# A change to a kernel

A Trainium2 kernel in raw Bass. Each change is traced through the code before it is run; then its result is given, and at the end why.

## The reference

~~~python
import numpy as np
import jax
import jax.numpy as jnp
def _softmax(x, axis=-1):
    return jax.nn.softmax(x, axis=axis)
def _gelu(x):
    return jax.nn.gelu(x, approximate=True)
def _silu(x):
    return jax.nn.silu(x)
def _sigmoid(x):
    return jax.nn.sigmoid(x)
def _layernorm(x, axis=-1, eps=1e-05):
    m = jnp.mean(x, axis=axis, keepdims=True)
    v = jnp.var(x, axis=axis, keepdims=True)
    return (x - m) / jnp.sqrt(v + eps)
def _scatter_add(tgt, idx, src, axis=0):
    return tgt.at[idx].add(src)
def _segment_sum(src, seg, n):
    return jax.ops.segment_sum(src, seg, n)
kernel_name = 'mk_gnn_ffn_d1_gnn_r32_56d0f5'
def setup_inputs(seed: int=0):
    np.random.seed(seed)
    _w = jnp.asarray
    def _rec_inputs():
        import jax
        import jax.numpy as jnp
        _gk = jax.random.key(seed)
        x = -0.0002117 + 1 * jax.random.normal(jax.random.fold_in(_gk, 1), (3125, 256), jnp.float32)
        _s = jax.random.randint(jax.random.fold_in(_gk, 2), (25000,), 0, 3125, jnp.int32)
        _d = jax.random.randint(jax.random.fold_in(_gk, 3), (25000,), 0, 3125, jnp.int32)
        _loop = jnp.arange(3125, dtype=jnp.int32)
        src = jnp.concatenate([_s, _d, _loop])
        dst = jnp.concatenate([_d, _s, _loop])
        _o = jnp.argsort(dst, stable=True)
        src = src[_o]
        dst = dst[_o]
        return (x, src, dst)
    x, src, dst = _rec_inputs()
    def _L0_gnn_setup():
        import jax, jax.numpy as jnp
        import numpy as np
        N_NODES = 3125
        N_EDGES = 50000
        NFEAT, NHID, NCLASS = (256, 512, 256)
        def _init_params(key):
            ks = jax.random.split(key, 8)
            s = 0.02
            p = {'W1a': jax.random.normal(ks[0], (NFEAT, NHID), jnp.float32) * s, 'b1a': jnp.zeros((NHID,), jnp.float32), 'W1b': jax.random.normal(ks[1], (NHID, NHID), jnp.float32) * s, 'b1b': jnp.zeros((NHID,), jnp.float32), 'W2a': jax.random.normal(ks[2], (NHID, NHID), jnp.float32) * s, 'b2a': jnp.zeros((NHID,), jnp.float32), 'W2b': jax.random.normal(ks[3], (NHID, NCLASS), jnp.float32) * s, 'b2b': jnp.zeros((NCLASS,), jnp.float32), 'eps1': jnp.zeros((), jnp.float32), 'eps2': jnp.zeros((), jnp.float32)}
            return p
        def _gin_agg(h, src, dst, eps, n_nodes):
            agg = jax.ops.segment_sum(h[src], dst, num_segments=n_nodes)
            return (1.0 + eps) * h + agg
        key = jax.random.key(seed)
        kx, ke, kp = jax.random.split(key, 3)
        x = jax.random.normal(kx, (N_NODES, NFEAT), jnp.float32)
        edge_index = jax.random.randint(ke, (2, N_EDGES), 0, N_NODES, jnp.int64)
        inp = {'x': x, 'edge_index': edge_index}
        inp.update(_init_params(kp))
        return inp
    _L0_gnn_all = _L0_gnn_setup()
    _L0_gnn_in = {k: v for k, v in _L0_gnn_all.items() if k in ('W1a', 'b1a', 'W1b', 'b1b', 'W2a', 'b2a', 'W2b', 'b2b', 'eps1', 'eps2')}
    del _L0_gnn_all
    def _L0_ffn_setup():
        import jax, jax.numpy as jnp
        import numpy as np
        B, S, D, E, H, K = (4, 128, 256, 8, 512, 2)
        key = jax.random.key(seed)
        ks = jax.random.split(key, 6)
        x = jax.random.normal(ks[0], (B, S, D), jnp.float32)
        Wg = jax.random.normal(ks[1], (D, E), jnp.float32) * 0.02
        bg = jnp.zeros((E,), jnp.float32)
        W1 = jax.random.normal(ks[2], (E, D, H), jnp.float32) * 0.02
        b1 = jnp.zeros((E, H), jnp.float32)
        W2 = jax.random.normal(ks[3], (E, H, D), jnp.float32) * 0.02
        b2 = jnp.zeros((E, D), jnp.float32)
        return {'x': x, 'Wg': Wg, 'bg': bg, 'W1': W1, 'b1': b1, 'W2': W2, 'b2': b2}
    _L0_ffn_all = _L0_ffn_setup()
    _L0_ffn_in = {k: v for k, v in _L0_ffn_all.items() if k in ('Wg', 'bg', 'W1', 'b1', 'W2', 'b2')}
    del _L0_ffn_all
    return {'x': x, 'src': src, 'dst': dst, 'L0_gnn_W1a': _L0_gnn_in['W1a'], 'L0_gnn_b1a': _L0_gnn_in['b1a'], 'L0_gnn_W1b': _L0_gnn_in['W1b'], 'L0_gnn_b1b': _L0_gnn_in['b1b'], 'L0_gnn_W2a': _L0_gnn_in['W2a'], 'L0_gnn_b2a': _L0_gnn_in['b2a'], 'L0_gnn_W2b': _L0_gnn_in['W2b'], 'L0_gnn_b2b': _L0_gnn_in['b2b'], 'L0_gnn_eps1': _L0_gnn_in['eps1'], 'L0_gnn_eps2': _L0_gnn_in['eps2'], 'L0_ffn_Wg': _L0_ffn_in['Wg'], 'L0_ffn_bg': _L0_ffn_in['bg'], 'L0_ffn_W1': _L0_ffn_in['W1'], 'L0_ffn_b1': _L0_ffn_in['b1'], 'L0_ffn_W2': _L0_ffn_in['W2'], 'L0_ffn_b2': _L0_ffn_in['b2']}
def reference(x, src, dst, L0_gnn_W1a, L0_gnn_b1a, L0_gnn_W1b, L0_gnn_b1b, L0_gnn_W2a, L0_gnn_b2a, L0_gnn_W2b, L0_gnn_b2b, L0_gnn_eps1, L0_gnn_eps2, L0_ffn_Wg, L0_ffn_bg, L0_ffn_W1, L0_ffn_b1, L0_ffn_W2, L0_ffn_b2):
    import jax
    import jax.numpy as jnp
    def _L0_gnn_ref(x, edge_index, W1a, b1a, W1b, b1b, W2a, b2a, W2b, b2b, eps1, eps2):
        import jax, jax.numpy as jnp
        import numpy as np
        N_NODES = 3125
        N_EDGES = 50000
        NFEAT, NHID, NCLASS = (256, 512, 256)
        def _init_params(key):
            ks = jax.random.split(key, 8)
            s = 0.02
            p = {'W1a': jax.random.normal(ks[0], (NFEAT, NHID), jnp.float32) * s, 'b1a': jnp.zeros((NHID,), jnp.float32), 'W1b': jax.random.normal(ks[1], (NHID, NHID), jnp.float32) * s, 'b1b': jnp.zeros((NHID,), jnp.float32), 'W2a': jax.random.normal(ks[2], (NHID, NHID), jnp.float32) * s, 'b2a': jnp.zeros((NHID,), jnp.float32), 'W2b': jax.random.normal(ks[3], (NHID, NCLASS), jnp.float32) * s, 'b2b': jnp.zeros((NCLASS,), jnp.float32), 'eps1': jnp.zeros((), jnp.float32), 'eps2': jnp.zeros((), jnp.float32)}
            return p
        def _gin_agg(h, src, dst, eps, n_nodes):
            agg = jax.ops.segment_sum(h[src], dst, num_segments=n_nodes)
            return (1.0 + eps) * h + agg
        src, dst = (edge_index[0], edge_index[1])
        n = x.shape[0]
        h = _gin_agg(x, src, dst, eps1, n)
        h = jax.nn.relu(h @ W1a + b1a)
        h = jax.nn.relu(h @ W1b + b1b)
        h = _gin_agg(h, src, dst, eps2, n)
        h = jax.nn.relu(h @ W2a + b2a)
        out = h @ W2b + b2b
        return out
    def _L0_ffn_ref(x, Wg, bg, W1, b1, W2, b2):
        import jax, jax.numpy as jnp
        import numpy as np
        B, S, D, E, H, K = (4, 128, 256, 8, 512, 2)
        Bv, Sv, Dv = x.shape
        gate_scores = x @ Wg + bg
        _, idx = jax.lax.top_k(gate_scores, K)
        mask = jax.nn.one_hot(idx, E, dtype=x.dtype).sum(axis=-2)
        xf = x.reshape(-1, Dv)
        mf = mask.reshape(-1, E)
        h = jax.nn.gelu(jnp.einsum('td,edh->teh', xf, W1) + b1[None], approximate=False)
        y = jnp.einsum('teh,ehd->ted', h, W2) + b2[None]
        out = jnp.einsum('ted,te->td', y, mf)
        return out.reshape(Bv, Sv, Dv)
    edge_index = jnp.stack([src, dst])
    x = x + _L0_gnn_ref(_layernorm(x, axis=-1), edge_index, L0_gnn_W1a, L0_gnn_b1a, L0_gnn_W1b, L0_gnn_b1b, L0_gnn_W2a, L0_gnn_b2a, L0_gnn_W2b, L0_gnn_b2b, L0_gnn_eps1, L0_gnn_eps2)
    x = x + _L0_ffn_ref(_layernorm(x, axis=-1)[None], L0_ffn_Wg, L0_ffn_bg, L0_ffn_W1, L0_ffn_b1, L0_ffn_W2, L0_ffn_b2)[0]
    return x
_drawn_inputs = setup_inputs
def setup_inputs(seed=0):
    import zlib
    import numpy as np
    out = dict(_drawn_inputs(seed))
    spreads = {'L0_gnn_b1a': (0.0, 0.1),
     'L0_gnn_b1b': (0.0, 0.1),
     'L0_gnn_b2a': (0.0, 0.1),
     'L0_gnn_b2b': (0.0, 0.1),
     'L0_ffn_bg': (0.0, 0.1),
     'L0_ffn_b1': (0.0, 0.282),
     'L0_ffn_b2': (0.0, 0.1)}
    factors = {}
    for name, (base, spread) in spreads.items():
        noise = np.random.default_rng([zlib.crc32(name.encode()), seed]).standard_normal(out[name].shape)
        drawn = base * np.exp(spread * noise) if base else spread * noise
        out[name] = jnp.asarray(drawn.astype(out[name].dtype))
    for name, factor in factors.items():
        out[name] = (out[name] * factor).astype(out[name].dtype)
    return out
~~~

## The kernel

This version passes the check below. Parts that the changes do not touch are left out, as marked.

~~~python
from contextlib import ExitStack
import concourse.bass as bass
from concourse import mybir
F32 = mybir.dt.float32
F32R = mybir.dt.float32r
F16 = mybir.dt.float16
I32 = mybir.dt.int32
U8 = mybir.dt.uint8
ALU = mybir.AluOpType
ACT = mybir.ActivationFunctionType
AX_X = mybir.AxisListType.X
ds = bass.ds
P = 128
LN_EPS = 1e-5
DT = 16
NB = 8
IG = 7
SG = 5
BW = 4
UB = 3
def gnn_moe_kernel(nc, x, src, dst, W1a, b1a, W1b, b1b, W2a, b2a, W2b, b2b, eps1, eps2,
                   Wg, bg, W1, b1, W2, b2, out):
    N, D = x.shape
    H = W1a.shape[1]
    E = Wg.shape[1]
    EDGES = src.shape[0]
    TILES = -(-N // P)
    FULL = N // P
    TAIL = N - FULL * P
    NP = TILES * P
    KD, KH = D // P, H // P
    CHUNKS = -(-EDGES // P)
    CFULL = EDGES // P
    CTAIL = EDGES - CFULL * P
    CB = -(-CHUNKS // P)
    CLAST = CHUNKS - (CB - 1) * P
    ATILES = NP // DT
    ITEMS = CHUNKS + ATILES - 1
    IGROUPS = -(-ITEMS // (2 * IG)) * 2
    IPAD = IGROUPS * IG
    MC = TILES * DT
    SW = 2 * P
    STRIPS = -(-NP // SW)
    SLAST = NP - (STRIPS - 1) * SW
    BLKS = -(-TILES // BW)
    QG = TILES // SG
    DIRECT = 13
    BLOCKS = -(-(2 * N + E * (P - 1)) // (P * UB)) * UB
    RB = TILES + 1
    BTURNS = BLOCKS // UB
    BTURNS_MIN = -(-2 * N // (P * UB))
    RW = D + 2
    GT = 5
# ... lines 54 to 57 left out
    with ExitStack() as ctx:
        def sb(name, shape, dt=F32):
            return ctx.enter_context(nc.sbuf_tensor(name, shape, dt))
        def at(off, name, shape, dt=F32):
            off = -(-off // 32) * 32
            with ExitStack() as s_:
                if off:
                    s_.enter_context(nc.sbuf_tensor(f"{name}_below", [P, off], U8))
                return s_.enter_context(nc.sbuf_tensor(name, shape, dt))
        def S(name):
            return ctx.enter_context(nc.semaphore(name))
        a_d = nc.dram_tensor("a_d", [STRIPS, P, TILES, SW], F32).ap()
        g_d = nc.dram_tensor("g_d", [TILES, P, 2 * H], F32).ap()
        rows_d = nc.dram_tensor("rows_d", [(E * RB + 1) * P, RW], F32).ap()
        y_d = nc.dram_tensor("y_d", [2 * NP + BLOCKS * P, D], F32).ap()
# ... lines 73 to 83 left out
        before = sb("before", [P, P])
# ... lines 85 to 104 left out
        XPO = DIRECT * 2 * H * 4
        RING = XPO + TILES * 2 * D * 4
        Z3 = RING + 3 * 2 * SG * SW * 4
        X2 = Z3 + 38912
        assert TILES * 2 * H * 4 <= RING
        o = 0
        pick_m = at(o, "pick_m", [P, 2, IG, MC], F16)
        o += 2 * IG * MC * 2
        pick_s = at(o, "pick_s", [P, 2, P, IG], F16)
        o += 2 * IG * P * 2
        edge_k, edge_h, edge_l = (at(o + k * CB * P * 2, f"edge_{c}", [P, CB, P], F16) for k, c in enumerate("khl"))
        o += 3 * CB * P * 2
        from_c = at(o, "from_c", [P, CB, IPAD], F16)
        o += CB * IPAD * 2
        in_c = at(o, "in_c", [P, CB, IPAD], F16)
        o += CB * IPAD * 2
        begun = at(o, "begun", [P, CB, ATILES], F16)
        o += CB * ATILES * 2
        item_h = at(o, "item_h", [P, IPAD], F16)
        o += IPAD * 2 + 16
        col_h = at(o, "col_h", [P, MC], F16)
        o += MC * 2
        col_g = at(o, "col_g", [P, P, IG], F16)
        o += P * IG * 2
        ones_h = at(o, "ones_h", [P, 2], F16)
        zero = at(o + 32, "zero", [P, 1])
        o += 64
        item_neg = at(o, "item_neg", [P, IPAD])
        o += IPAD * 4
        key_part, key = (at(o + k * IPAD * 4, n, [P, IPAD]) for k, n in enumerate(("key_part", "key")))
        o += 2 * IPAD * 4
        src_low = at(o, "src_low", [P, IPAD], F16)
        o += IPAD * 2 + 16
        assert IPAD * 4 % 32 == 0 and o <= XPO
        o = X2 - 18432
        edge_s, edge_d, e1, e2, e3 = (at(o + k * CB * P * 4, n, [P, CB, P], I32)
                                      for k, n in enumerate(("edge_s", "edge_d", "e1", "e2", "e3")))
        o += 5 * CB * P * 4
        next_d = at(o, "next_d", [P, CB], I32)
# ... lines 144 to 208 left out
        psum = ctx.enter_context(nc.psum_tensor("psum", [P, 8 * 512], F32))
        bank = [psum[:, i * 512:(i + 1) * 512] for i in range(8)]
        NWEIGHTS = 13
        edges_in, pad_made, x_in, weights_in, consts = (
            S("edges_in"), S("pad_made"), S("x_in"), S("weights_in"), S("consts"))
        spans_made, cols_made, cols_read, counted, tables_made = (
            S("spans_made"), S("cols_made"), S("cols_read"), S("counted"), S("tables_made"))
        onehots, items_done, bank_free, evac = S("onehots"), S("items_done"), S("bank_free"), S("evac")
# ... lines 217 to 241 left out
        CP = [P] * (CB - 1) + [CLAST]
        def tiles_of(b):
            return range(b * BW, min(b * BW + BW, TILES))
        def width(b):
            return len(tiles_of(b)) * P
        def group_of(L, b, q):
            return (L * BLKS + b) * QG + q
        def after(L, b):
            return (L, b + 1) if b + 1 < BLKS else (L + 1, 0)
        def diag_of(b, q):
            return [t for t in tiles_of(b) if t // SG == q]
# ... lines 253 to 258 left out
        def strips_of(b):
            return range(2 * b, min(2 * b + 2, STRIPS))
        def staged_slot(t):
            return t - DIRECT if DIRECT <= t < FULL else None
        def middle_turns(engine):
            engine.wait_ge(blocks_made, 1)
            return engine.value_load(turns_i[0:1, 0:1], min_val=BTURNS_MIN - 2, max_val=BTURNS - 2)
        block = ctx.enter_context(nc.Block())
        @block.sync
        def _(sp):
# ... lines 269 to 278 left out
            with nc.allow_non_contiguous_dma(reason="biases as columns, one scalar for all partitions"):
                loads = [
# ... lines 281 to 290 left out
                    (b1b_c[:, :], b1b.rearrange("(k p) -> p k", p=P)),
                    (b2b_all[:, :], b2b.rearrange("(a n) -> a n", a=1).to_broadcast([P, D])),
                    (bg_all[:, :], bg.rearrange("(a n) -> a n", a=1).to_broadcast([P, E])),
                ]
                assert len(loads) == NWEIGHTS
                for to, of in loads:
                    sp.dma_start(to, of).then_inc(weights_in, 16)
            sp.wait_ge(consts, 18)
            sp.dma_start(rows_d[E * RB * P:(E * RB + 1) * P, :], fill[:, :]).then_inc(fill_put, 16)
            def load_group(L, b, q):
                g = group_of(L, b, q)
                if g >= 3:
                    sp.wait_ge(ring_used, g - 2)
                if q == 0:
                    for s in strips_of(b):
                        sp.wait_ge(strip_put[s], 16)
                if width(b) == BW * P:
                    sp.dma_start(ring[:, g % 3, :, :, :].bitcast(F32),
                                 a_d[2 * b:2 * b + 2, :, q * SG:q * SG + SG, :].rearrange("u p s d -> p u s d")).then_inc(ring_in[g % 3], 16)
                else:
                    sp.dma_start(ring[:, g % 3, 0, :, 0:P].bitcast(F32), a_d[2 * b, :, q * SG:q * SG + SG, 0:P]).then_inc(ring_in[g % 3], 16)
            for s in range(STRIPS):
                sp.wait_ge(evac, min((s + 1) * (SW // DT), ATILES) // 2)
                w = SW if s < STRIPS - 1 else SLAST
                sp.dma_start(a_d[s, :, :, 0:w], strip[:, s % 2, :, 0:w].bitcast(F32)).then_inc(strip_put[s], 16)
# ... lines 316 to 338 left out
            sp.dma_start(b2_all[:, :, :].rearrange("p e d -> p (e d)"),
                         b2.rearrange("e d -> (e d)").rearrange("(a n) -> a n", a=1).to_broadcast([P, E * D])).then_inc(bias2_in, 16)
            def load_block(m, c):
                u = c % UB
                pos = sp.value_load(block_pos_i[0:1, ds(m * UB + c, 1)], min_val=0, max_val=E * RB)
                if c >= UB:
                    sp.wait_ge(bx_turned, m * UB + (c + 1 - UB))
                    sp.wait_ge(dest_made, m * UB + (c + 1 - UB))
                sp.dma_start(xb[:, u, :], rows_d.rearrange("(b p) r -> b p r", p=P)[ds(pos, 1), :, :]
                             .rearrange("b p r -> (b p) r")).then_inc(block_in[u], 16)
            sp.wait_ge(ends_made, 1)
            for e in range(E):
                end = sp.value_load(ends_i[0:1, e:e + 1], min_val=e * RB * P, max_val=e * RB * P + N)
                sp.dma_start(rows_d[ds(end, P), :], fill[:, :]).then_inc(fill_put, 16)
            middle = middle_turns(sp)
            for k in range(2):
# ... lines 355 to 374 left out
        def _(pool):
# ... lines 376 to 379 left out
            pool.memset(xp_f[:, FULL, 1, :], 0.0).then_inc(pad_made, 1)
            pool.iota(chunk_id[:, :], [[P, CB]], base=0, channel_multiplier=1, **f32).then_inc(consts, 1)
            pool.iota(item_h[:, :], [[1, IPAD]], base=0, channel_multiplier=0, **f32).then_inc(consts, 1)
            pool.memset(ones_h[:, :], 1.0).then_inc(consts, 1)
            pool.memset(zero[:, :], 0.0).then_inc(consts, 1)
            pool.iota(item_neg[:, :], [[-512, IPAD]], base=0, channel_multiplier=0, **f32).then_inc(consts, 1)
            pool.iota(item_row[0:1, :], [[1, IPAD]], base=1, channel_multiplier=0, **f32).then_inc(consts, 1)
            pool.iota(col_h[:, :], [[1, MC]], base=0, channel_multiplier=0, **f32).then_inc(consts, 1)
            pool.memset(ones[:, :], 1.0).then_inc(consts, 1)
            pool.memset(ident[:, :], 0.0).then_inc(consts, 1)
            pool.iota(expert_id[:, :, :], [[0, BW], [1, E]], base=0, channel_multiplier=0, **f32).then_inc(consts, 1)
            pool.iota(block_row[:, :], [[P, BLOCKS]], base=0, channel_multiplier=0, **f32).then_inc(consts, 1)
            pool.iota(row_of[:, :], [[1, 1]], base=0, channel_multiplier=1, **f32).then_inc(consts, 1)
            pool.iota(region[:, :], [[RB * P, E]], base=0, channel_multiplier=0, **f32).then_inc(consts, 1)
            pool.memset(fill[:, 0:D], 0.0).then_inc(consts, 1)
            pool.iota(fill[:, D:D + 1], [[1, 1]], base=NP, channel_multiplier=1, **f32).then_inc(consts, 1)
            pool.memset(fill[:, D + 1:D + 2], -1.0).then_inc(consts, 1)
            pool.wait_ge(consts, 16)
            pool.affine_select(out=ident[:, :], in_=ident[:, :], compare_op=ALU.not_equal, fill=1.0,
                               base=0, pattern=[[-1, P]], channel_multiplier=1).then_inc(consts, 1)
            pool.affine_select(out=before[:, :], in_=ones[:, :], compare_op=ALU.is_gt, fill=0.0,
                               base=0, pattern=[[1, P]], channel_multiplier=-1).then_inc(consts, 1)
            pool.iota(col_g[:, :, :], [[1, P], [0, IG]], base=0, channel_multiplier=0, **f32).then_inc(consts, 1)
            def split_x(t):
                pool.wait_ge(xn_hi, t + 1)
                pool.tensor_tensor(xp[:, t, 1, :], xp_f[:, t, 1, :], xp[:, t, 0, :].bitcast(F32), ALU.subtract).then_inc(xp_made, 1)
            for t in range(TILES):
                split_x(t)
            for t in range(DIRECT, FULL):
# ... lines 409 to 414 left out
            pool.tensor_tensor(xs[:, :, :], xs[:, :, :],
                               b2b_all[:, :].rearrange("p (t d) -> p t d", t=1).to_broadcast([P, TILES, D]),
                               ALU.add).then_inc(xs_biased, 1)
            for b in range(BLKS):
# ... lines 419 to 421 left out
                else:
                    pool.wait_ge(ring_used, group_of(1, 0, 0))
                pool.iota(rows[:, k, 0:n, D:D + 1], [[P, n], [0, 1]], base=b * BW * P, channel_multiplier=1, **f32).then_inc(rows_id, 1)
                pool.wait_ge(rows_id, b + 1)
                pool.wait_ge(slots_made, b + 1)
                for j, t in enumerate(tiles_of(b)):
                    r = P if t < FULL else TAIL
                    for c in range(2):
                        pool.indirect_dma_start(rows_d[:, :], bass.IndirectOffsetOnAxis(slot_i[0:r, c, t:t + 1], 0),
                                                rows[0:r, k, j, :], None).then_inc(scattered[k], 16)
            middle = middle_turns(pool)
            with pool.Fori(0, middle + 2) as n:
                for u in range(UB):
                    pool.wait_ge(by_out, n * UB + (u + 1))
                    pool.nop(nofuse=True)
                    pool.indirect_dma_start(y_d[:, :], bass.IndirectOffsetOnAxis(dest_i[:, u:u + 1], 0),
                                            yb[:, u, :], None).then_inc(block_put[u], 16)
        @block.scalar
        def _(act):
# ... lines 441 to 448 left out
            act.wait_ge(cols_made, 3)
            act.copy(src_low[:, :], psum[:, 2048:2048 + IPAD]).then_inc(cols_read, 1)
            act.wait_ge(var_made, 1)
            act.activation(ln[:, 1, :], ln[:, 0, :], ACT.Sqrt).then_inc(root_made, 1)
            end_of = [act.alloc_register(f"end_of{k}") for k in range(4)]
            end = act.alloc_register("end")
            def pair(p):
                return psum[:, (p % 4) * 1024:(p % 4) * 1024 + 1024].rearrange("p (t c) -> p t c", t=2)[:, :, 0:MC]
            def clear(p):
                act.copy(pair(p), zero[:, :].rearrange("p (a b) -> p a b", a=1).to_broadcast([P, 2, MC])).then_inc(bank_free, 1)
            def norm(t):
                act.activation(xp_f[:, t, 1, :], xp_f[:, t, 1, :], ACT.Identity,
                               bias=ln[:, 5, t:t + 1], scale=ln[:, 4, t:t + 1]).then_inc(xn_made, 1)
            def round_x(t):
                act.wait_ge(xn_made, t + 1)
                act.copy(xp[:, t, 0, :], xp_f[:, t, 1, :]).then_inc(xn_hi, 1)
            act.wait_ge(tables_made, 2)
            act.wait_ge(cols_read, 2)
            for p in range(NB // 2):
                clear(p)
# ... lines 469 to 486 left out
            def take_sums(b):
                act.wait_ge(ring_used, group_of(0, b, QG))
                for f in range(KD):
                    act.copy(aT[:, f, 0:width(b)], bank[(b % 2) * KD + f][:, 0:width(b)]).then_inc(aT_out, 1)
            def relus(b, sem, to, bias, done):
                for m in range(KH):
                    act.wait_ge(sem, b * KH + m + 1)
                    act.activation(to[:, m, 0:width(b)], bank[4 + m][:, 0:width(b)], ACT.Relu, bias=bias[:, m:m + 1]).then_inc(done, 1)
            def round_g(b):
                for j, t in enumerate(tiles_of(b)):
                    act.wait_ge(down, t + 1)
                    n = staged_slot(t)
                    if n is None:
                        act.copy(gp[:, t, 0, :], bank[4 + j]).then_inc(g_hi, 1)
                    else:
                        if n >= 2:
                            act.wait_ge(g_put[n % 2], 16 * (n // 2))
                        act.copy(g_st[:, n % 2, 0, :], bank[4 + j]).then_inc(g_hi, 1)
# ... lines 505 to 510 left out
            def residual(b):
                act.wait_ge(ring_used, group_of(1, b, QG))
                if b:
                    act.wait_ge(w2b_done, b * BW)
                for f in range(KH):
                    act.activation(a2T[:, f, 0:width(b)], bank[(b % 2) * 4 + f][:, 0:width(b)], ACT.Relu,
                                   bias=b2a_c[:, f:f + 1]).then_inc(a2T_out, 1)
            def root(b):
                act.wait_ge(x2_var, b + 1)
                act.activation(ln[:, 1, b * BW:b * BW + len(tiles_of(b))], ln[:, 0, b * BW:b * BW + len(tiles_of(b))],
                               ACT.Sqrt).then_inc(x2_root, 1)
            def take_turned(b):
                n = len(tiles_of(b))
                act.wait_ge(xn2_turned, b + 1)
                for h in range(0, n, 2):
                    k = min(2, n - h)
                    act.copy(gT[:, h:h + k, :, :].rearrange("p j k n -> p (j k n)"),
                             bank[(b % 2) * 4 + 2 + h // 2][:, 0:k * D]).then_inc(xn2_out, 1)
# ... lines 529 to 532 left out
            def take_x(m, c):
                act.wait_ge(bx_turned, m * UB + (c + 1))
                act.copy(xbT[:, :, :], bank[3][:, 0:KD * P].rearrange("p (k n) -> p k n", k=KD)).then_inc(bx_out, 1)
            def gelu(m, c):
                u = c % UB
                e = act.value_load(block_expert_i[0:1, ds(m * UB + c, 1)], min_val=0, max_val=E - 1)
                act.wait_ge(bh, m * UB + (c + 1))
                if c >= UB:
                    act.wait_ge(by, m * UB + (c + 1 - UB))
                act.nop(nofuse=True)
                for k in range(KH):
                    act.activation(hbT[u][:, k, :], bank[u][:, k * P:k * P + P], ACT.Gelu,
                                   bias=b1_c[:, ds(e, 1), k:k + 1].rearrange("p e k -> p (e k)")).then_inc(bg_out, 1)
            middle = middle_turns(act)
            take_x(0, 0)
# ... lines 548 to 556 left out
            take_x(middle, 2 * UB - 1)
            gelu(middle, 2 * UB - 2)
            gelu(middle, 2 * UB - 1)
        @block.tensor
        def _(pe):
            HALVES = ((0, 512), (512, IPAD - 512))
            pe.wait_ge(consts, 18)
            pe.wait_ge(spans_made, 1)
            for o_, n in HALVES:
                for b in range(CB):
                    mm = pe.matmul(psum[0:1, 3072 + o_:3072 + o_ + n], ones_h[0:CP[b], 0:1], from_c[0:CP[b], b, o_:o_ + n],
                                   start=(b == 0), stop=(b == CB - 1))
            for b in range(CB):
                mm = pe.matmul(psum[0:1, 3072 + IPAD:3072 + IPAD + ATILES], ones_h[0:CP[b], 0:1], begun[0:CP[b], b, :],
                               start=(b == 0), stop=(b == CB - 1))
            mm.then_inc(counted, 1)
            pe.wait_ge(spans_made, 2)
            for k, of in enumerate((edge_h, edge_k, edge_l)):
                for o_, n in HALVES:
                    for b in range(CB):
                        mm = pe.matmul(psum[:, k * 1024 + o_:k * 1024 + o_ + n], of[0:CP[b], b, :], in_c[0:CP[b], b, o_:o_ + n],
                                       start=(b == 0), stop=(b == CB - 1))
                mm.then_inc(cols_made, 1)
            reg = [pe.alloc_register(f"item{k}") for k in range(IG + 1)]
            turn = pe.alloc_register("turn")
            pe.wait_ge(tables_made, 2)
            with pe.Fori(0, IGROUPS // 2) as n:
                for h in range(2):
                    for k in range(0, IG + 1, 4):
                        pe.load(reg[k:k + 4], table[0:1, ds(n * 2 + h, 1), k:k + 4].rearrange("p g k -> p (g k)"))
                    pe.reg_alu(turn, reg[IG], 1, ALU.max)
                    pe.wait_ge(bank_free, pe.snap(turn, min_val=1, max_val=ATILES // 2))
                    pe.wait_ge(onehots, n * 2 + (h + 1))
                    for k in range(IG):
                        off = pe.snap(reg[k], min_val=0, max_val=(NB - 1) * 512)
                        pe.matmul(psum[:, ds(off, MC)], pick_s[:, h, :, k], pick_m[:, h, k, :], start=False, stop=False,
                                  skip_group_check=True).then_inc(items_done, 1)
            def sums(L, b, q):
                g, w, pieces = group_of(L, b, q), width(b), (xp, gp)[L]
                F = (KD, KH)[L]
                base = ((b % 2) * KD, (b % 2) * 4)[L]
                pe.wait_ge(ring_in[g % 3], 16 * (g // 3 + 1))
                if diag_of(b, q):
                    pe.wait_ge(diag_made, diag_upto[L, b, q])
                for s in range(q * SG, q * SG + SG):
                    mine = s in tiles_of(b)
                    for k in range(2):
                        for f in range(F):
                            last = s == TILES - 1 and k == 1
                            to, of = bank[base + f], pieces[:, s, k, f * P:f * P + P]
                            moving = (ring[:, g % 3, :, s % SG, :] if w == BW * P else ring[:, g % 3, 0, s % SG, 0:P])
                            mm = pe.matmul(to[:, 0:w], of, moving, start=(s == 0 and k == 0), stop=last and not mine)
                            if mine:
                                j = s - b * BW
                                mm = pe.matmul(to[:, j * P:j * P + P], of, diag_lo[:, (L * BLKS + b) % 2, j, :], start=False, stop=last)
                mm.then_inc(ring_used, 1)
            def up_product(b):
                pe.wait_ge(aT_out, (b + 1) * KD)
                pe.wait_ge(g_lo, b * BW)
                for m in range(KH):
                    for k in range(KD):
                        mm = pe.matmul(bank[4 + m][:, 0:width(b)], w1a[:, k, m * P:m * P + P], aT[:, k, 0:width(b)],
                                       start=(k == 0), stop=(k == KD - 1))
                    mm.then_inc(up, 1)
            def mid_product(b):
                pe.wait_ge(up_out, (b + 1) * KH)
                for m in range(KH):
                    for k in range(KH):
                        mm = pe.matmul(bank[4 + m][:, 0:width(b)], w1b[:, k, m * P:m * P + P], hT[:, k, 0:width(b)],
                                       start=(k == 0), stop=(k == KH - 1))
                    mm.then_inc(mid, 1)
            def down_product(b, js):
                pe.wait_ge(mid_out, (b + 1) * KH)
                for j in js:
                    if b * BW + j >= TILES:
                        continue
                    for k in range(KH):
                        mm = pe.matmul(bank[4 + j], h2T[:, k, j * P:j * P + P], w2a[:, k, :], start=(k == 0), stop=(k == KH - 1))
                    mm.then_inc(down, 1)
# ... lines 636 to 663 left out
            def out_product(b):
                pe.wait_ge(a2T_out, (b + 1) * KH)
                for j, t in enumerate(tiles_of(b)):
                    for k in range(KH):
                        mm = pe.matmul(bank[(b % 2) * 4 + j // 2][:, (j % 2) * D:(j % 2) * D + D], a2T[:, k, j * P:j * P + P],
                                       w2b[:, k, :], start=(k == 0), stop=(k == KH - 1))
                    mm.then_inc(w2b_done, 1)
            def turn_rows(b):
                pe.wait_ge(xn2_made, b + 1)
                for j, t in enumerate(tiles_of(b)):
                    for k in range(KD):
                        mm = pe.transpose(bank[(b % 2) * 4 + 2 + j // 2][:, (j % 2) * D + k * P:(j % 2) * D + k * P + P],
                                          rows[:, b % 2, j, k * P:k * P + P], ident[:, :])
                mm.then_inc(xn2_turned, 1)
            def gate(b):
                n = len(tiles_of(b))
                pe.wait_ge(xn2_out, min((b + 1) * 2, 2 * BLKS - 1))
                for j in range(n):
                    for k in range(KD):
                        mm = pe.matmul(bank[(b % 2) * 4][:, j * E:j * E + E], gT[:, j, k, :], wg[:, k, :],
                                       start=(k == 0), stop=(k == KD - 1))
                mm.then_inc(gate_sum, 1)
            def place(b):
                pe.wait_ge(picked, b + 1)
                n = len(tiles_of(b))
                chosen = either[:, b * BW:b * BW + n, :].rearrange("p t e -> p (t e)")
                to = bank[(b % 2) * 4 + 1]
                pe.matmul(to[:, 0:n * E], before[:, :], chosen, start=True, stop=True)
                pe.matmul(to[:, BW * E:BW * E + n * E], ones[:, :], chosen, start=True, stop=True).then_inc(placed, 1)
# ... lines 693 to 717 left out
            def turn_x(m, c):
                u = c % UB
                pe.wait_ge(block_in[u], m * 16 + (c // UB + 1) * 16)
                for k in range(KD):
                    mm = pe.transpose(bank[3][:, k * P:k * P + P], xb[:, u, k * P:k * P + P], ident[:, :])
                mm.then_inc(bx_turned, 1)
            def first_product(m, c):
                u = c % UB
                pe.wait_ge(bx_out, m * UB + (c + 1))
                pe.wait_ge(w_copied, m * UB + (c + 1))
                if c >= UB:
                    pe.wait_ge(bg_out, m * (UB * KH) + (c + 1 - UB) * KH)
                for q in range(KH):
                    for k in range(KD):
                        mm = pe.matmul(bank[u][:, q * P:q * P + P], w_now[u][:, k, q * P:q * P + P], xbT[:, k, :],
                                       start=(k == 0), stop=(k == KD - 1))
                mm.then_inc(bh, 1)
            def second_product(m, c):
                u = c % UB
                e = pe.value_load(block_expert_i[0:1, ds(m * UB + c, 1)], min_val=0, max_val=E - 1)
                if c >= UB:
                    pe.wait_ge(by_out, m * UB + (c + 1 - UB))
                for k in range(KH):
                    pe.wait_ge(bg_out, m * (UB * KH) + (c * KH + k + 1))
                    mm = pe.matmul(bank[5 + u][:, 0:D], hbT[u][:, k, :], we2[:, ds(e, 1), k, :].rearrange("p e n -> p (e n)"),
                                   start=(k == 0), stop=(k == KH - 1))
                mm.then_inc(by, 1)
            def step(m, c):
                first_product(m, c + 1)
                turn_x(m, c + 2)
                second_product(m, c)
# ... lines 749 to 763 left out
        def _(v):
            made = [0]
            def then(ins):
                made[0] += 1
                ins.then_inc(dve, 1)
                v.wait_ge(dve, made[0])
            v.wait_ge(edges_in, 16 * 9)
            v.wait_ge(consts, 7)
            v.tensor_scalar(e1[:, 0:CB - 1, :], edge_d[:, 0:CB - 1, :], 4, None, ALU.arith_shift_right)
            v.tensor_scalar(e1[0:CLAST, CB - 1, :], edge_d[0:CLAST, CB - 1, :], 4, None, ALU.arith_shift_right)
            then(v.tensor_scalar(next_d[:, :], next_d[:, :], 4, None, ALU.arith_shift_right))
            first_, start_, end_ = (span_c[:, k, :] for k in range(3))
            for b in range(CB):
                r = slice(0, CP[b])
# ... lines 778 to 782 left out
            for b in range(CB):
                r = slice(0, CP[b])
                v.tensor_scalar(from_c[r, b, :], item_h[r, :], start_[r, b:b + 1], None, ALU.is_ge)
                ins = v.tensor_scalar(begun[r, b, :], item_h[r, 0:ATILES], first_[r, b:b + 1], None, ALU.is_ge)
            then(ins)
            v.tensor_copy(key_part[0:1, 0:1], item_neg[0:1, 0:1]).then_inc(spans_made, 1)
            for b in range(CB):
                r = slice(0, CP[b])
# ... lines 791 to 804 left out
            then(v.tensor_tensor(row_t[one, :], item_row[one, :], psum[one, 3072:3072 + IPAD], ALU.subtract))
            then(v.tensor_scalar(row_t[one, :], row_t[one, :], float(ATILES - 1), None, ALU.min))
            then(v.tensor_copy(row_i[one, :], row_t[one, :]))
            v.tensor_scalar(table[one, :, 0:IG], row_i[one, :].rearrange("p (g k) -> p g k", k=IG), NB - 1, 9,
                            ALU.bitwise_and, ALU.logical_shift_left)
            last_t = row_i[one, :].rearrange("p (g k) -> p g k", k=IG)[:, :, IG - 1:IG]
            then(v.tensor_scalar(table[one, :, IG:IG + 1], last_t, 1, None, ALU.arith_shift_right))
            v.tensor_scalar(table[one, :, IG:IG + 1], table[one, :, IG:IG + 1], 1, None, ALU.add).then_inc(tables_made, 1)
            then(v.tensor_tensor(row_ends[one, :], psum[one, 3072 + IPAD:3072 + IPAD + ATILES], item_row[one, 0:ATILES], ALU.add))
            odd = row_ends[one, :].rearrange("p (k t) -> p k t", t=2)[:, :, 1]
            then(v.tensor_scalar(ends[one, :], odd, -1.0, None, ALU.add))
            v.memset(ends[one, ATILES // 2 - 1:ATILES // 2], IPAD).then_inc(tables_made, 1)
            v.wait_ge(cols_made, 2)
            then(v.scalar_tensor_tensor(out=key_part[:, :], in0=psum[:, 0:IPAD], scalar=512.0, in1=item_neg[:, :],
                                        op0=ALU.mult, op1=ALU.add))
            v.tensor_tensor(key[:, :], key_part[:, :], psum[:, 1024:1024 + IPAD], ALU.add).then_inc(cols_read, 1)
            def rstd_of(lo, hi, roots, n_roots, made_sem):
                veps, root, rec, quo, rstd = (ln[:, k, lo:hi] for k in range(5))
                mean, half_gap = mv[:, lo:hi, 0], mv[:, lo:hi, 1]
                st = [stats[:, lo:hi, k] for k in range(6)]
                v.tensor_tensor(mean, st[1], st[4], ALU.add)
                v.tensor_tensor(half_gap, st[1], st[4], ALU.subtract)
                then(v.tensor_tensor(veps, st[2], st[5], ALU.add))
                v.tensor_scalar(mean, mean, 0.5, None, ALU.mult)
                then(v.tensor_scalar(half_gap, half_gap, 0.5, None, ALU.mult))
                v.tensor_scalar(veps, veps, 1.0 / D, LN_EPS, ALU.mult, ALU.add)
                then(v.tensor_tensor(half_gap, half_gap, half_gap, ALU.mult))
                v.tensor_tensor(veps, veps, half_gap, ALU.add).then_inc(made_sem, 1)
                v.wait_ge(roots, n_roots)
                then(v.reciprocal(rec, root))
                then(v.tensor_tensor(quo, veps, rec, ALU.mult))
                then(v.tensor_tensor(quo, quo, root, ALU.add))
                then(v.tensor_scalar(quo, quo, 0.5, None, ALU.mult))
                then(v.reciprocal(rstd, quo))
            v.wait_ge(x_in, 32)
# ... lines 840 to 842 left out
            rstd_of(0, TILES, root_made, 1, var_made)
            v.scalar_tensor_tensor(out=ln[:, 5, :], in0=mv[:, :, 0], scalar=-1.0, in1=ln[:, 4, :], op0=ALU.mult,
                                   op1=ALU.mult).then_inc(rstd_made, 1)
            def onehot_group(i, h):
                v.tensor_tensor(pick_s[:, h, :, :],
                                src_low[:, ds(i, IG)].rearrange("p (a k) -> p a k", a=1).to_broadcast([P, P, IG]),
                                col_g[:, :, :], ALU.is_equal)
                for k in range(IG):
                    ins = v.tensor_scalar(pick_m[:, h, k, :], col_h[:, :], key[:, ds(i + k, 1)], None, ALU.is_equal)
                ins.then_inc(onehots, 1)
            v.wait_ge(consts, 19)
            v.wait_ge(cols_read, 2)
            for h in range(2):
                onehot_group(h * IG, h)
            with v.Fori(1, IGROUPS // 2) as n:
                for h in range(2):
                    v.wait_ge(items_done, n * (2 * IG) + (h - 1) * IG)
                    onehot_group(n * (2 * IG) + h * IG, h)
            v.wait_ge(weights_in, 16 * NWEIGHTS)
            then(v.tensor_scalar(scale[:, :], scale[:, :], 1.0, None, ALU.add))
            def diag(L, b, q):
                g = group_of(L, b, q)
# ... lines 865 to 875 left out
            def rest_of_g(b):
                for j, t in enumerate(tiles_of(b)):
                    n = staged_slot(t)
                    v.wait_ge(g_hi, t + 1)
                    hi, lo = ((gp[:, t, k, :] for k in range(2)) if n is None else (g_st[:, n % 2, k, :] for k in range(2)))
                    v.tensor_tensor(lo, bank[4 + j], hi.bitcast(F32), ALU.subtract).then_inc(g_lo, 1)
# ... lines 882 to 897 left out
            def add_residual(b):
                if b == 0:
                    v.wait_ge(xs_biased, 1)
                for j, t in enumerate(tiles_of(b)):
                    if j % 2 == 0:
                        v.wait_ge(w2b_done, min(t + 2, TILES))
                    ins = v.tensor_tensor(xs[:, t, :], xs[:, t, :], bank[(b % 2) * 4 + j // 2][:, (j % 2) * D:(j % 2) * D + D], ALU.add)
                ins.then_inc(x2_made, 1)
                v.wait_ge(x2_made, b + 1)
# ... lines 907 to 919 left out
            def pick_block(b):
# ... lines 921 to 940 left out
                if b == BLKS - 1:
                    then(v.tensor_tensor(either[:, ts, :], first[:, ts, :], second[:, ts, :], ALU.add))
                    v.tensor_scalar(either[:, FULL, :], either[:, FULL, :], real[:, :], None, ALU.mult).then_inc(picked, 1)
                else:
                    v.tensor_tensor(either[:, ts, :], first[:, ts, :], second[:, ts, :], ALU.add).then_inc(picked, 1)
# ... lines 946 to 1010 left out
            then(v.scalar_tensor_tensor(out=block_pos[:, 1, :], in0=block_row[:, :], scalar=1.0 / P, in1=block_pos[:, 0, :],
                                        op0=ALU.mult, op1=ALU.add))
            v.tensor_scalar(block_pos_i[:, :], block_pos[:, 1, :], float(E * RB), None, ALU.min).then_inc(blocks_made, 1)
            v.wait_ge(blocks_made, 1)
            def prepare(m, c):
                i, u = m * UB + c, c % UB
                v.wait_ge(block_in[u], m * 16 + (c // UB + 1) * 16)
                node, expert = xb[:, u, D:D + 1], xb[:, u, D + 1:D + 2]
                v.tensor_scalar(dest[:, 0, ds(i, 1)], expert, block_expert[:, ds(i, 1)], float(NP), ALU.not_equal, ALU.mult)
                v.scalar_tensor_tensor(out=dest[:, 1, ds(i, 1)], in0=expert, scalar=0.0, in1=block_row[:, ds(i, 1)],
                                       op0=ALU.is_lt, op1=ALU.mult)
                v.tensor_copy(dest[:, 2, ds(i, 1)], node).then_inc(dest_made, 1)
                e = v.value_load(block_expert_i[0:1, ds(i, 1)], min_val=0, max_val=E - 1)
                if c >= UB:
                    v.wait_ge(bh, m * UB + (c + 1 - UB))
                v.tensor_copy(w_now[u][:, :, :], we1[:, ds(e, 1), :, :].rearrange("p e k n -> p (e k) n")).then_inc(w_copied, 1)
            def take_y(m, c):
                i, u = m * UB + c, c % UB
                e = v.value_load(block_expert_i[0:1, ds(i, 1)], min_val=0, max_val=E - 1)
                v.wait_ge(dest_made, m * UB + (c + 1))
                if c >= UB:
                    v.wait_ge(block_put[u], m * 16 + (c // UB) * 16)
                v.scalar_tensor_tensor(out=dest_i[:, u:u + 1], in0=dest[:, 0, ds(i, 1)], scalar=dest[:, 1, ds(i, 1)],
                                       in1=dest[:, 2, ds(i, 1)], op0=ALU.add, op1=ALU.add)
                v.wait_ge(by, m * UB + (c + 1))
                v.tensor_tensor(yb[:, u, :], bank[5 + u][:, 0:D], b2_all[:, ds(e, 1), :].rearrange("p e d -> p (e d)"),
                                ALU.add).then_inc(by_out, 1)
# ... lines 1038 to 1056 left out
_INS = ['x', 'src', 'dst', 'L0_gnn_W1a', 'L0_gnn_b1a', 'L0_gnn_W1b', 'L0_gnn_b1b', 'L0_gnn_W2a', 'L0_gnn_b2a',
        'L0_gnn_W2b', 'L0_gnn_b2b', 'L0_gnn_eps1', 'L0_gnn_eps2', 'L0_ffn_Wg', 'L0_ffn_bg', 'L0_ffn_W1', 'L0_ffn_b1',
        'L0_ffn_W2', 'L0_ffn_b2']
def kernel(**inputs):
# ... lines 1061 to 1066 left out
    for name in _INS:
        a = _np.ascontiguousarray(inputs[name]).reshape(_np.shape(inputs[name]) or (1,))
        arrays[f"in_{name}_dram"] = a
        args.append(nc.dram_tensor(f"in_{name}_dram", a.shape, _mybir.dt.from_np(a.dtype), kind="ExternalInput").ap())
    shape = tuple(inputs["x"].shape)
    args.append(nc.dram_tensor("out_0_dram", shape, _mybir.dt.float32, kind="ExternalOutput").ap())
# ... lines 1073 to 1076 left out
~~~

## The check

Each version is built for the chip and then run in the instruction-level simulator with its race detector on. The run must end, and the outputs must be finite and agree with the reference within bounds. A version can fail by a data race, a semaphore race, a deadlock, NaN or inf, wrong values, a read of memory that it has not written, or a refusal by the build. The simulator fills memory that was never written with NaN and refuses most reads of bytes that still belong to an earlier tile. The race detector takes semaphore waits and drains, with what follows from them, as order. Queue order serves between TensorE's matmuls and transposes, except in the row-tile case below; on another engine it does not order a compute instruction's write after an earlier compute instruction's read, whatever the distance. It also counts as data races, when nothing orders them, two engines on one PSUM bank and 32-partition quadrant, reads included; two matmuls from different row tiles of one tiling mode into one bank and quadrant; and two Pool instructions in which different Q7 cores both read or both write the same 16 partitions, the cores being counted from each operand's start partition. A wait on an engine's compute instruction covers its earlier compute instructions. Most reads of SBUF or PSUM bytes last written under another tensor's name are refused, padding included.

## Change 1, to the kernel above

~~~diff
--- before.py
+++ after.py
@@ -108,7 +108,7 @@
         X2 = Z3 + 38912
         assert TILES * 2 * H * 4 <= RING
         o = 0
-        pick_m = at(o, "pick_m", [P, 2, IG, MC], F16)
+        pick_m = at(o, "pick_m", [P, 2, MC, IG], F16)
         o += 2 * IG * MC * 2
         pick_s = at(o, "pick_s", [P, 2, P, IG], F16)
         o += 2 * IG * P * 2
@@ -122,17 +122,17 @@
         o += CB * ATILES * 2
         item_h = at(o, "item_h", [P, IPAD], F16)
         o += IPAD * 2 + 16
-        col_h = at(o, "col_h", [P, MC], F16)
-        o += MC * 2
-        col_g = at(o, "col_g", [P, P, IG], F16)
-        o += P * IG * 2
+        col_g = at(o, "col_g", [P, MC, IG], F16)
+        o += MC * IG * 2
         ones_h = at(o, "ones_h", [P, 2], F16)
         zero = at(o + 32, "zero", [P, 1])
         o += 64
         item_neg = at(o, "item_neg", [P, IPAD])
         o += IPAD * 4
-        key_part, key = (at(o + k * IPAD * 4, n, [P, IPAD]) for k, n in enumerate(("key_part", "key")))
-        o += 2 * IPAD * 4
+        key_part = at(o, "key_part", [P, IPAD])
+        o += IPAD * 4
+        key = at(o, "key", [P, IPAD], F16)
+        o += IPAD * 2 + 16
         src_low = at(o, "src_low", [P, IPAD], F16)
         o += IPAD * 2 + 16
         assert IPAD * 4 % 32 == 0 and o <= XPO
@@ -295,7 +295,7 @@
                 assert len(loads) == NWEIGHTS
                 for to, of in loads:
                     sp.dma_start(to, of).then_inc(weights_in, 16)
-            sp.wait_ge(consts, 18)
+            sp.wait_ge(consts, 17)
             sp.dma_start(rows_d[E * RB * P:(E * RB + 1) * P, :], fill[:, :]).then_inc(fill_put, 16)
             def load_group(L, b, q):
                 g = group_of(L, b, q)
@@ -384,7 +384,6 @@
             pool.memset(zero[:, :], 0.0).then_inc(consts, 1)
             pool.iota(item_neg[:, :], [[-512, IPAD]], base=0, channel_multiplier=0, **f32).then_inc(consts, 1)
             pool.iota(item_row[0:1, :], [[1, IPAD]], base=1, channel_multiplier=0, **f32).then_inc(consts, 1)
-            pool.iota(col_h[:, :], [[1, MC]], base=0, channel_multiplier=0, **f32).then_inc(consts, 1)
             pool.memset(ones[:, :], 1.0).then_inc(consts, 1)
             pool.memset(ident[:, :], 0.0).then_inc(consts, 1)
             pool.iota(expert_id[:, :, :], [[0, BW], [1, E]], base=0, channel_multiplier=0, **f32).then_inc(consts, 1)
@@ -394,12 +393,12 @@
             pool.memset(fill[:, 0:D], 0.0).then_inc(consts, 1)
             pool.iota(fill[:, D:D + 1], [[1, 1]], base=NP, channel_multiplier=1, **f32).then_inc(consts, 1)
             pool.memset(fill[:, D + 1:D + 2], -1.0).then_inc(consts, 1)
-            pool.wait_ge(consts, 16)
+            pool.wait_ge(consts, 15)
             pool.affine_select(out=ident[:, :], in_=ident[:, :], compare_op=ALU.not_equal, fill=1.0,
                                base=0, pattern=[[-1, P]], channel_multiplier=1).then_inc(consts, 1)
             pool.affine_select(out=before[:, :], in_=ones[:, :], compare_op=ALU.is_gt, fill=0.0,
                                base=0, pattern=[[1, P]], channel_multiplier=-1).then_inc(consts, 1)
-            pool.iota(col_g[:, :, :], [[1, P], [0, IG]], base=0, channel_multiplier=0, **f32).then_inc(consts, 1)
+            pool.iota(col_g[:, :, :], [[1, MC], [0, IG]], base=0, channel_multiplier=0, **f32).then_inc(consts, 1)
             def split_x(t):
                 pool.wait_ge(xn_hi, t + 1)
                 pool.tensor_tensor(xp[:, t, 1, :], xp_f[:, t, 1, :], xp[:, t, 0, :].bitcast(F32), ALU.subtract).then_inc(xp_made, 1)
@@ -560,7 +559,7 @@
         @block.tensor
         def _(pe):
             HALVES = ((0, 512), (512, IPAD - 512))
-            pe.wait_ge(consts, 18)
+            pe.wait_ge(consts, 17)
             pe.wait_ge(spans_made, 1)
             for o_, n in HALVES:
                 for b in range(CB):
@@ -589,7 +588,7 @@
                     pe.wait_ge(onehots, n * 2 + (h + 1))
                     for k in range(IG):
                         off = pe.snap(reg[k], min_val=0, max_val=(NB - 1) * 512)
-                        pe.matmul(psum[:, ds(off, MC)], pick_s[:, h, :, k], pick_m[:, h, k, :], start=False, stop=False,
+                        pe.matmul(psum[:, ds(off, MC)], pick_s[:, h, :, k], pick_m[:, h, :, k], start=False, stop=False,
                                   skip_group_check=True).then_inc(items_done, 1)
             def sums(L, b, q):
                 g, w, pieces = group_of(L, b, q), width(b), (xp, gp)[L]
@@ -768,7 +767,7 @@
                 ins.then_inc(dve, 1)
                 v.wait_ge(dve, made[0])
             v.wait_ge(edges_in, 16 * 9)
-            v.wait_ge(consts, 7)
+            v.wait_ge(consts, 6)
             v.tensor_scalar(e1[:, 0:CB - 1, :], edge_d[:, 0:CB - 1, :], 4, None, ALU.arith_shift_right)
             v.tensor_scalar(e1[0:CLAST, CB - 1, :], edge_d[0:CLAST, CB - 1, :], 4, None, ALU.arith_shift_right)
             then(v.tensor_scalar(next_d[:, :], next_d[:, :], 4, None, ALU.arith_shift_right))
@@ -846,11 +845,11 @@
             def onehot_group(i, h):
                 v.tensor_tensor(pick_s[:, h, :, :],
                                 src_low[:, ds(i, IG)].rearrange("p (a k) -> p a k", a=1).to_broadcast([P, P, IG]),
-                                col_g[:, :, :], ALU.is_equal)
-                for k in range(IG):
-                    ins = v.tensor_scalar(pick_m[:, h, k, :], col_h[:, :], key[:, ds(i + k, 1)], None, ALU.is_equal)
-                ins.then_inc(onehots, 1)
-            v.wait_ge(consts, 19)
+                                col_g[:, 0:P, :], ALU.is_equal)
+                v.tensor_tensor(pick_m[:, h, :, :],
+                                key[:, ds(i, IG)].rearrange("p (a k) -> p a k", a=1).to_broadcast([P, MC, IG]),
+                                col_g[:, :, :], ALU.is_equal).then_inc(onehots, 1)
+            v.wait_ge(consts, 18)
             v.wait_ge(cols_read, 2)
             for h in range(2):
                 onehot_group(h * IG, h)
~~~

### Trace

1. The hunks in order.
- `pick_m` goes from `[P, 2, IG, MC]` to `[P, 2, MC, IG]`, same bytes.
- `col_h` is dropped, `col_g` grows to `[P, MC, IG]`, `key` becomes F16, and the offsets behind them move.
- The waits on `consts` in sync, pool and tensor go 18 to 17, 16 to 15 and 18 to 17.
- The `col_h` iota and its increment go, and the `col_g` iota counts to MC.
- The matmul's moving operand becomes `pick_m[:, h, :, k]`.
- The vector waits go 7 to 6 and 19 to 18.
- `onehot_group` replaces seven `tensor_scalar` compares by one `tensor_tensor`, which increments `onehots`.

2. Sizes by hand. N=3125 gives TILES=25, FULL=24, NP=3200 and MC=400. EDGES=53125 gives CHUNKS=416, CB=4 and CLAST=32. ATILES=200, ITEMS=615, IGROUPS=88, IPAD=616.

3. Do the overlaid buffers still fit and stay apart? XPO = 13·2·512·4 = 53248.
- pick_m occupies 0 to 11200, pick_s runs to 14784, and the three edge tensors run to 17856.
- from_c runs to 22784, in_c to 27712, begun to 29312, and item_h with its pad to 30560.
- col_g takes 400·7·2 = 5600, to 36160. ones_h and zero end at 36224.
- item_neg runs to 38688, key_part to 41152, key (1232+16) to 42400 and src_low to 43648.

All starts are multiples of 32: 30560=955·32, 36160=1130·32, 41152=1286·32, 42400=1325·32. `at` therefore rounds nothing up and no neighbours overlap. `assert IPAD * 4 % 32 == 0 and o <= XPO` holds, since 2464=77·32.

4. Do later owners of these bytes collide with the larger `col_g`? The range below XPO is the range of the DIRECT tiles of `gp`. ACT writes the high parts of those in `round_g` after `down`, and the vector engine writes the low parts in `rest_of_g` after `g_hi`. `down` follows PE's products, which follow the item loop, and that loop waits for `onehots`. The last vector read of `col_g` and `key` is the instruction that makes the last `onehots` increment, so it lies before those writes. The exact address of `gp` is on an omitted line.

5. Count `consts`. chunk_id, item_h, ones_h, zero, item_neg and item_row make 6. ones, ident, expert_id, block_row, row_of, region, the fill memset, the fill iota and the fill -1 memset make 15. Then the two `affine_select` make 17, and `col_g` makes 18. `pool.wait_ge(consts, 15)` covers `ident` and `ones`. Sync's 17 covers `fill`, and PE's 17 covers `before`, `ident` and `ones_h`. The vector engine's `wait_ge(consts, 6)` covers item_h, item_neg and item_row. `v.wait_ge(consts, 18)` covers the whole of `col_g`. No wait exceeds the total of 18, and all increments come from one engine.

6. Does ACT still have `zero` before `clear(p)`? It waits `tables_made` 2, raised by the vector engine after its `consts` 6, and `zero` is the fourth. The chain closes that read.

7. Who writes `key` before the first read? `v.tensor_tensor(key[:, :], key_part[:, :], psum[:, 1024:1024 + IPAD], ALU.add).then_inc(cols_read, 1)` writes all 616 columns. ACT's copy gives the other `cols_read` increment, so `v.wait_ge(cols_read, 2)` needs both. That orders the reads of `key` and `src_low`, same engine included. The add has one PSUM input and an SBUF output, which VectorE allows with a cast.

8. Shapes of the new compare. `key[:, ds(i, IG)]` is `[P, 7]`, viewed `[P, 1, 7]` and broadcast to `[P, 400, 7]`. `col_g` and `pick_m[:, h, :, :]` are `[P, 400, 7]`. Element (m, k) is `key[i+k] == m`, which is what the seven compares stored at (k, m). `pick_s` reads `col_g[:, 0:P, :]`, whose entry (a, k) is a as before. Both inputs start at partition 0, so there is no differing-quadrant pair. F16 starts at an even byte satisfy element alignment for any i.

9. The PE side. `pick_m[:, h, :, k]` is 400 elements with step 7 and partitions from dim 0, against an output of 400 fp32 columns in one bank. `pick_s[:, h, :, k]` already has step 7. The stride costs speed; the output stays within 512 columns.

10. Reuse of the halves. The prologue writes groups 0 and 1, and `onehots` reaches 2. In trip n=1, h=0 waits `items_done` 14-7=7, so group 0's matmuls are done; h=1 waits 14. In a middle trip n=20 the waits are 273 and 280, before groups 40 and 41. In the last trip n=43 they are 595 and 602, before groups 86 and 87 with items 602..608 and 609..615. The index end 616 equals IPAD. PE needs `onehots` n·2+h+1, which is 88 at the end, and one increment per group gives 88. The increment sits on the later vector instruction, and a wait on it covers the earlier `pick_s` write.

11. Is F16 `key` exact where it matters? `col_g` reaches 399, and F16 holds integers to 2048 exactly. A matching key is an integer in 0..399. With a local column in that span, a mismatch by tiles has the form 512·d + local with nonzero d. It is at most -113 or at least 512, and rounding to F16 moves neither into 0..399. `key_part` stays F32, so the subtraction happens before rounding.

12. Can a mismatch overflow F16, beyond 65504? Real edges of one chunk are neighbours in sorted order. A chunk of 128 edges at about 17 per node spans about 8 nodes, so d is small. Item 615 is the padding item: ITEMS is 615 and IPAD is 616. If no chunk owns it, the `in_c` column is zero, both matmuls give 0, and `key_part` is -512·615 = -314880. That value in F16 is outside the range and may become -inf. Whether the last chunk's end includes item 615 depends on the padded `next_d` and on the making of `in_c`, both omitted.

13. What would such a value do? It is only read by `ALU.is_equal` against 0..399, which gives 0 for -inf and for a clamped -65504 alike. `pick_m` is then 0, and no product or sum takes `key` itself. No NaN can form from it and nothing reaches an output. A check on intermediates could still object to an infinity. The Trainium skill does not say how the cast overflows. This remains a possibility.

14. Does the builder object to an F16 result of an add? It is an elementwise add, not an accumulation along an axis, and pool's iotas already write F16 constants. No printed line makes it a reduction.

15. Weighing. Counts, slots, space and shapes close. The riskiest new access is the F16 `key`, for item 615 above all. The compare against `col_g` closes its numerical effect, since an out-of-range value matches nothing. The remaining doubt is a possible infinity in an intermediate, which rests on omitted lines. The forecast is a pass.

Verdict before the run: it passes the check (chance of passing: 72 in 100).

### Result

The version produced NaN or inf.

~~~text
NonfiniteError: key has 297200 nonfinite elements, 82.92410714285714%
~~~

## Trying a fix

Steps 12 and 13 named this fault. 297200 of 358400 (`[P, 400, 7]`, 82.92%) is 400·743. 743 = 128 + 5·123: item 615's lanes plus, likely, the last chunk's 123 padding lanes in items 610 to 614. The repair must clamp both ways in F32 before the F16 write.

~~~diff
--- before.py
+++ after.py
@@ -817,5 +817,6 @@
             then(v.scalar_tensor_tensor(out=key_part[:, :], in0=psum[:, 0:IPAD], scalar=512.0, in1=item_neg[:, :],
                                         op0=ALU.mult, op1=ALU.add))
-            v.tensor_tensor(key[:, :], key_part[:, :], psum[:, 1024:1024 + IPAD], ALU.add).then_inc(cols_read, 1)
+            then(v.tensor_tensor(key_part[:, :], key_part[:, :], psum[:, 1024:1024 + IPAD], ALU.add))
+            v.tensor_scalar(key[:, :], key_part[:, :], -1.0, float(MC), ALU.max, ALU.min).then_inc(cols_read, 1)
             def rstd_of(lo, hi, roots, n_roots, made_sem):
                 veps, root, rec, quo, rstd = (ln[:, k, lo:hi] for k in range(5))
~~~

The sum stays in F32, where the earlier version held it. The clamp keeps 0 to 399 exactly and sends every other integer to -1 or 400, which `col_g` never holds. `then` orders the in-place sum before the clamp, and `cols_read` still rises once here, after the PSUM read. No space is added. The remaining risks are an omitted count on `dve` and a second fault hidden behind the infinity; both look small. Chance of passing: 90 in 100.

The patched version passed the check.

The run confirms that the key stays finite once clamped in F32; the patched version was not run on a chip. The patch cures the fault and keeps the single compare, at the price of one vector instruction and a wait on `dve`. "Steps 12 and 13 named this fault" goes too far: they weigh item 615 alone, as a possibility. That no chunk owns item 615, and what the padding lanes of the last chunk hold, rest on omitted lines; the split of 743 is inferred from the arithmetic. That the repair "must clamp both ways" was not shown: the message gives no sign of the values, and the lower clamp alone was not run.

## Why change 1 failed

The rule is the check's own: outputs and, as the message shows, operands on the way must be free of NaN and infinity. Before the change the F32 `key` held the far mismatches as finite numbers; fp16 ends at 65504. On a chip an infinite or saturated key still fails `ALU.is_equal` with 0..399, so likely only the checker objects. That was not run.

The trace in hindsight. Step 12 reached the arithmetic and the range of F16 for item 615. For the items that a chunk owns, it looked at "Real edges of one chunk" only. It never asked about the slots without an edge there: CTAIL = 5 leaves 123 of them in the last chunk, in every item that this chunk owns.

Step 13 is where the weighing went wrong, though its facts about the compare hold. It argued that "nothing reaches an output" and called an objection "a possibility", although the stated check lists "NaN or inf" among its failures, apart from wrong values. Harmlessness in the compare does not answer that rule. ITEMS = 615 against IPAD = 616, CTAIL, `item_neg` with step -512 and the F16 `key` showed the danger before the run.

Step 15 repeats the error: the compare closes only the numerical effect, yet the infinity in an intermediate was left as a small doubt behind a forecast of a pass. Step 11 is right that 0..399 stay exact and that rounding moves no mismatch into that range; it did not ask whether the far ones fit F16. The counts of steps 3, 5 and 10 hold.

To carry over. When an intermediate is narrowed to fp16, bound it over padding items and the empty slots of a partial last chunk as well as over real data. An out-of-range value that a later compare ignores still fails a check for infinity on the way.
